# Turned scores of tiles 3 to 6 computed from stacked 128-row operands built by DMA in the reused space of two weight staging buffers

A Trainium2 kernel in raw Bass, reviewed for correctness before it was run.

## The reference

~~~python
import numpy as np
import jax
import jax.numpy as jnp
def _softmax(x, axis=-1):
    return jax.nn.softmax(x, axis=axis)
def _gelu(x):
    return jax.nn.gelu(x, approximate=True)
def _silu(x):
    return jax.nn.silu(x)
def _sigmoid(x):
    return jax.nn.sigmoid(x)
def _layernorm(x, axis=-1, eps=1e-05):
    m = jnp.mean(x, axis=axis, keepdims=True)
    v = jnp.var(x, axis=axis, keepdims=True)
    return (x - m) / jnp.sqrt(v + eps)
def _scatter_add(tgt, idx, src, axis=0):
    return tgt.at[idx].add(src)
def _segment_sum(src, seg, n):
    return jax.ops.segment_sum(src, seg, n)
kernel_name = 'mk_xattn_ffn_d1_seqx_r8_f614dd'
def setup_inputs(seed: int=0):
    np.random.seed(seed)
    _w = jnp.asarray
    def _rec_inputs():
        import jax
        import jax.numpy as jnp
        _rk = jax.random.key(seed)
        x = -0.0003929 + 0.9999 * jax.random.normal(jax.random.fold_in(_rk, 1), (16, 64, 512), jnp.float32)
        _lenS = 64 - jax.random.randint(jax.random.fold_in(_rk, 7), (16,), 0, max(1, 64 // 4) + 1, jnp.int32)
        _lenS2 = 64 - jax.random.randint(jax.random.fold_in(_rk, 8), (16,), 0, max(1, 64 // 4) + 1, jnp.int32)
        _ctx_4096P = jax.random.normal(jax.random.fold_in(_rk, 11), (16, 16, 512), jnp.float32)
        _ctx_4096c = jax.random.dirichlet(jax.random.fold_in(_rk, 511), 0.3 * jnp.ones((16,), jnp.float32), (16, 64))
        _ctx_4096t = jnp.einsum('bsk,bkd->bsd', _ctx_4096c, _ctx_4096P)
        _ctx_4096t = _ctx_4096t * jax.lax.rsqrt(jnp.mean(jnp.square(_ctx_4096t)) + 1e-12) * 0.953939
        ctx_4096 = 2.81802e-05 + 1.00001 * (_ctx_4096t + 0.3 * jax.random.normal(jax.random.fold_in(_rk, 611), (16, 64, 512), jnp.float32))
        itok_BxS2_0_2047 = jax.random.randint(jax.random.fold_in(_rk, 12), (16, 64), 0, 256, jnp.int32)
        return (x, ctx_4096, itok_BxS2_0_2047)
    x, ctx_4096, itok_BxS2_0_2047 = _rec_inputs()
    def _L0_xattn_setup():
        import jax, jax.numpy as jnp
        import numpy as np
        HIDDEN = 512
        N_HEADS = 32
        N_KV_HEADS = 8
        HEAD_DIM = HIDDEN // N_HEADS
        N_REP = N_HEADS // N_KV_HEADS
        ROPE_THETA = 10000.0
        B, S = (2, 256)
        def _rotate_half(x):
            x1, x2 = jnp.split(x, 2, axis=-1)
            return jnp.concatenate((-x2, x1), axis=-1)
        def _rope_cos_sin(position_ids):
            inv_freq = 1.0 / ROPE_THETA ** (jnp.arange(0, HEAD_DIM, 2, dtype=jnp.float32) / HEAD_DIM)
            freqs = position_ids[..., None].astype(jnp.float32) * inv_freq
            emb = jnp.concatenate((freqs, freqs), axis=-1)
            return (jnp.cos(emb)[:, None, :, :], jnp.sin(emb)[:, None, :, :])
        key = jax.random.key(seed)
        ks = jax.random.split(key, 9)
        sc = 1.0 / np.sqrt(HIDDEN)
        query = jax.random.normal(ks[0], (B, S, HIDDEN), jnp.float32)
        key_t = jax.random.normal(ks[1], (B, S, HIDDEN), jnp.float32)
        value = jax.random.normal(ks[2], (B, S, HIDDEN), jnp.float32)
        position_ids = jnp.sort(jax.random.randint(ks[3], (B, S), 0, S), axis=-1)
        Wq = jax.random.normal(ks[4], (HIDDEN, N_HEADS * HEAD_DIM), jnp.float32) * sc
        Wk = jax.random.normal(ks[5], (HIDDEN, N_KV_HEADS * HEAD_DIM), jnp.float32) * sc
        Wv = jax.random.normal(ks[6], (HIDDEN, N_KV_HEADS * HEAD_DIM), jnp.float32) * sc
        Wo = jax.random.normal(ks[7], (N_HEADS * HEAD_DIM, HIDDEN), jnp.float32) * sc
        return {'query': query, 'key': key_t, 'value': value, 'position_ids': position_ids, 'Wq': Wq, 'Wk': Wk, 'Wv': Wv, 'Wo': Wo}
    _L0_xattn_all = _L0_xattn_setup()
    _L0_xattn_in = {k: v for k, v in _L0_xattn_all.items() if k in ('Wq', 'Wk', 'Wv', 'Wo')}
    del _L0_xattn_all
    def _L0_ffn_setup():
        import jax, jax.numpy as jnp
        import numpy as np
        IN_F = 512
        OUT_F = 512
        RANK = 8
        NUM_EXPERTS = 64
        TOP_K = 16
        ROUTER_DIM = 16
        ALPHA = 32
        SCALING = ALPHA / TOP_K
        BOTTLENECK = NUM_EXPERTS * RANK
        key = jax.random.key(seed)
        ks = jax.random.split(key, 5)
        x = jax.random.normal(ks[0], (4, 512, IN_F), dtype=jnp.float32)
        bound_a = float(np.sqrt(6.0 / IN_F))
        A_w = jax.random.uniform(ks[1], (BOTTLENECK, IN_F), jnp.float32, -bound_a, bound_a)
        B_w = jax.random.normal(ks[2], (OUT_F, BOTTLENECK), dtype=jnp.float32) * 0.02
        Wq_w = jax.random.normal(ks[3], (ROUTER_DIM, IN_F), dtype=jnp.float32) * 0.02
        keys = jax.random.normal(ks[4], (NUM_EXPERTS, ROUTER_DIM), dtype=jnp.float32) * 0.01
        return {'x': x, 'A_w': A_w, 'B_w': B_w, 'Wq_w': Wq_w, 'keys': keys}
    _L0_ffn_all = _L0_ffn_setup()
    _L0_ffn_in = {k: v for k, v in _L0_ffn_all.items() if k in ('A_w', 'B_w', 'Wq_w', 'keys')}
    del _L0_ffn_all
    return {'x': x, 'ctx_4096': ctx_4096, 'itok_BxS2_0_2047': itok_BxS2_0_2047, 'L0_xattn_Wq': _L0_xattn_in['Wq'], 'L0_xattn_Wk': _L0_xattn_in['Wk'], 'L0_xattn_Wv': _L0_xattn_in['Wv'], 'L0_xattn_Wo': _L0_xattn_in['Wo'], 'L0_ffn_A_w': _L0_ffn_in['A_w'], 'L0_ffn_B_w': _L0_ffn_in['B_w'], 'L0_ffn_Wq_w': _L0_ffn_in['Wq_w'], 'L0_ffn_keys': _L0_ffn_in['keys']}
def reference(x, ctx_4096, itok_BxS2_0_2047, L0_xattn_Wq, L0_xattn_Wk, L0_xattn_Wv, L0_xattn_Wo, L0_ffn_A_w, L0_ffn_B_w, L0_ffn_Wq_w, L0_ffn_keys):
    import jax
    import jax.numpy as jnp
    def _L0_xattn_ref(query, key, value, position_ids, Wq, Wk, Wv, Wo):
        import jax, jax.numpy as jnp
        import numpy as np
        HIDDEN = 512
        N_HEADS = 32
        N_KV_HEADS = 8
        HEAD_DIM = HIDDEN // N_HEADS
        N_REP = N_HEADS // N_KV_HEADS
        ROPE_THETA = 10000.0
        B, S = (2, 256)
        def _rotate_half(x):
            x1, x2 = jnp.split(x, 2, axis=-1)
            return jnp.concatenate((-x2, x1), axis=-1)
        def _rope_cos_sin(position_ids):
            inv_freq = 1.0 / ROPE_THETA ** (jnp.arange(0, HEAD_DIM, 2, dtype=jnp.float32) / HEAD_DIM)
            freqs = position_ids[..., None].astype(jnp.float32) * inv_freq
            emb = jnp.concatenate((freqs, freqs), axis=-1)
            return (jnp.cos(emb)[:, None, :, :], jnp.sin(emb)[:, None, :, :])
        nb, q_len, _ = query.shape
        q = jnp.einsum('bse,ef->bsf', query, Wq).reshape(nb, q_len, N_HEADS, HEAD_DIM).transpose(0, 2, 1, 3)
        k = jnp.einsum('bse,ef->bsf', key, Wk).reshape(nb, q_len, N_KV_HEADS, HEAD_DIM).transpose(0, 2, 1, 3)
        v = jnp.einsum('bse,ef->bsf', value, Wv).reshape(nb, q_len, N_KV_HEADS, HEAD_DIM).transpose(0, 2, 1, 3)
        cos, sin = _rope_cos_sin(position_ids)
        q = q * cos + _rotate_half(q) * sin
        k = k * cos + _rotate_half(k) * sin
        k = jnp.repeat(k, N_REP, axis=1)
        v = jnp.repeat(v, N_REP, axis=1)
        scale = 1.0 / jnp.sqrt(jnp.asarray(HEAD_DIM, q.dtype))
        scores = jnp.einsum('bhqd,bhkd->bhqk', q, k) * scale
        probs = jax.nn.softmax(scores, axis=-1)
        ctx = jnp.einsum('bhqk,bhkd->bhqd', probs, v)
        ctx = ctx.transpose(0, 2, 1, 3).reshape(nb, q_len, N_HEADS * HEAD_DIM)
        return jnp.einsum('bsf,fe->bse', ctx, Wo)
    def _L0_ffn_ref(x, A_w, B_w, Wq_w, keys):
        import jax, jax.numpy as jnp
        import numpy as np
        IN_F = 512
        OUT_F = 512
        RANK = 8
        NUM_EXPERTS = 64
        TOP_K = 16
        ROUTER_DIM = 16
        ALPHA = 32
        SCALING = ALPHA / TOP_K
        BOTTLENECK = NUM_EXPERTS * RANK
        q = jnp.einsum('bsd,rd->bsr', x, Wq_w)
        scores = jnp.einsum('bsr,er->bse', q, keys)
        top_vals, top_idx = jax.lax.top_k(scores, TOP_K)
        top_w = jax.nn.softmax(top_vals, axis=-1)
        gate = jnp.sum(jax.nn.one_hot(top_idx, NUM_EXPERTS, dtype=top_w.dtype) * top_w[..., None], axis=-2)
        z = jnp.einsum('bsd,nd->bsn', x, A_w)
        z = z.reshape(*z.shape[:-1], NUM_EXPERTS, RANK)
        z_gated = (z * gate[..., None]).reshape(*z.shape[:-2], BOTTLENECK)
        out = jnp.einsum('bsn,on->bso', z_gated, B_w) * SCALING
        return out
    x = x + _L0_xattn_ref(_layernorm(x, axis=-1), ctx_4096, ctx_4096, itok_BxS2_0_2047, L0_xattn_Wq, L0_xattn_Wk, L0_xattn_Wv, L0_xattn_Wo)
    x = x + _L0_ffn_ref(_layernorm(x, axis=-1), L0_ffn_A_w, L0_ffn_B_w, L0_ffn_Wq_w, L0_ffn_keys)
    return x
_drawn_inputs = setup_inputs
def setup_inputs(seed=0):
    import zlib
    import numpy as np
    out = dict(_drawn_inputs(seed))
    spreads = {}
    factors = {}
    for name, (base, spread) in spreads.items():
        noise = np.random.default_rng([zlib.crc32(name.encode()), seed]).standard_normal(out[name].shape)
        drawn = base * np.exp(spread * noise) if base else spread * noise
        out[name] = jnp.asarray(drawn.astype(out[name].dtype))
    for name, factor in factors.items():
        out[name] = (out[name] * factor).astype(out[name].dtype)
    return out
~~~

## The kernel before

This version passed the check below.

Parts that the change does not touch are left out, as marked.

~~~python
import numpy as np
import concourse.bass as bass
from concourse import mybir
from contextlib import ExitStack
F32 = mybir.dt.float32
F32R = mybir.dt.float32r
I32 = mybir.dt.int32
ALU = mybir.AluOpType
ACT = mybir.ActivationFunctionType
AX = mybir.AxisListType
P = 128
BATCH = 64
D = 512
DK = D // P
HD = 16
KVH = 8
REP = 4
RAW = 2
RAW_Q = 1
FIRST = 3
DIRECT = 4
LATE = 3
XN = 6
PAIRS = KVH // 2
HALF_H = KVH // 2
ROWS = P // 2
QUAD = P // 4
KV = KVH * HD
E = 64
RANK = 8
TOP = 16
ROUTER = 16
AM = E + D
HALF = AM // 2
Z0 = HALF - E
TOKENS = 1024
T = TOKENS // P
J = HD // 2
EPS = 1e-5
SCALE = float(HD) ** -0.5
GATE_SCALE = 32 / TOP
STEPS = 12
WARM = 9
TAKEN = -3.0e38
MAGIC = 1.5 * 2.0 ** 23
TWO_PI = 2 * np.pi
PI_A = float(np.round(TWO_PI * 2 ** 8) / 2 ** 8)
PI_B = float(np.round((TWO_PI - PI_A) * 2 ** 20) / 2 ** 20)
PI_C = float(np.float32(TWO_PI - PI_A - PI_B))
PI_LOW = float(np.nextafter(np.float32(np.pi), np.float32(0)))
def build(nc, x, xT, cT, pos, wq, wqT, wkv, wo, aT, router, bT, out):
    ctx = ExitStack()
    with ctx:
        def sb(name, shape, dt=F32):
            return ctx.enter_context(nc.sbuf_tensor(name, shape, dt))
        def pb(name, shape):
            return ctx.enter_context(nc.psum_tensor(name, shape, F32))
        def sem(name):
            return ctx.enter_context(nc.semaphore(name))
        x_sb = sb("x_sb", [P, XN, D])
        cT_in = sb("cT_in", [P, 2, DK, P])
        wq_sb = sb("wq_sb", [P, DK, D])
        wkv_sb = sb("wkv_sb", [P, DK, 2 * KV])
        pos_sb = sb("pos_sb", [P, T], I32)
        wq_hi, wq_lo = sb("wq_hi", [P, DK, D], F32R), sb("wq_lo", [P, DK, D], F32R)
        wkv_hi, wkv_lo = sb("wkv_hi", [P, DK, 2 * KV], F32R), sb("wkv_lo", [P, DK, 2 * KV], F32R)
        wo_hi, wo_lo = sb("wo_hi", [P, REP, D], F32R), sb("wo_lo", [P, REP, D], F32R)
        am_hi, am_lo = sb("am_hi", [P, DK, AM], F32R), sb("am_lo", [P, DK, AM], F32R)
        b_hi, b_lo = sb("b_hi", [P, DK, D], F32R), sb("b_lo", [P, DK, D], F32R)
        am_sb = sb("am_sb", [P, DK, AM])
        late = sb("late", [P, REP, D])
        wo_sb, x2, z_sb, zg = late[:], late[:, 0:2, :], late[:, 2, :], late[:, 3, :]
        b_sb = sb("b_sb", [P, DK, D])
        warm = sb("warm", [P, D], mybir.dt.bfloat16)
        ident = sb("ident", [P, P])
        head_mask = sb("head_mask", [P, KVH])
        half_mask = sb("half_mask", [P, HALF_H])
        pick = sb("pick", [P, PAIRS, 2, 2, 2])
        pick_sum = sb("pick_sum", [P, 2, 2])
        sel = sb("sel", [P, 2, P], F32R)
        freq = sb("freq", [P, J])
        preload = sb("preload", [P, 2])
        half_pi = sb("half_pi", [P, 1])
        neg_half = sb("neg_half", [P, 1])
        pos_f = sb("pos_f", [P, T])
        ang = sb("ang", [P, T, J])
        turns = sb("turns", [P, T, J])
        rem = sb("rem", [P, 3, T, J])
        abs_r = sb("abs_r", [P, T, J])
        cs, cs_q = sb("cs", [P, T, 2 * HD]), sb("cs_q", [P, 2 * HD])
        sums = sb("sums", [P, DK])
# ... lines 92 to 101 left out
        kT_hi, kT_lo = sb("kT_hi", [P, P], F32R), sb("kT_lo", [P, P], F32R)
        qT_hi = sb("qT_hi", [P, 2, 2, REP, BATCH], F32R)
        qT_lo = sb("qT_lo", [P, 2, 2, REP, BATCH], F32R)
        k_bd_hi = sb("k_bd_hi", [P, 2, 2, HALF_H, BATCH], F32R)
        k_bd_lo = sb("k_bd_lo", [P, 2, 2, HALF_H, BATCH], F32R)
        v_bd = sb("v_bd", [P, 2, 2, PAIRS, 2 * HD])
        m_split = sb("m_split", [P, 2, PAIRS, 2, 2 * KVH], F32R)
        mT = sb("mT", [P, 2, P], F32R)
        eT = sb("eT", [P, PAIRS, 2, REP * BATCH])
        router_sb = eT[:, 0].rearrange("p b n -> p (b n)")[:, 0:P + E]
        o_s, inv_late = sb("o_s", [P, 2, HD, 2, HD]), sb("inv_late", [P, 2, HD])
        o_t, o_n = sb("o_t", [P, HD, 2, HD]), sb("o_n", [P, D])
        oT_hi = sb("oT_hi", [P, REP, 2, BATCH], F32R)
        oT_lo = sb("oT_lo", [P, REP, 2, BATCH], F32R)
        x2_sum, x2_mean = sb("x2_sum", [P, 1]), sb("x2_mean", [P, 1])
        x2_c = sb("x2_c", [P, D])
        bn2, mv2, ve2, rstd2 = sb("bn2", [P, 6]), sb("mv2", [P, 2]), sb("ve2", [P, 1]), sb("rstd2", [P, 1])
        x2T_hi, x2T_lo = sb("x2T_hi", [P, DK, P], F32R), sb("x2T_lo", [P, DK, P], F32R)
        s_sb, s_a, s_b = sb("s_sb", [P, E]), sb("s_a", [P, E]), sb("s_b", [P, E])
        top_a, top_b = sb("top_a", [P, 8]), sb("top_b", [P, 8])
        neg_max, e_sum, e_inv, g_scale = (sb(n, [P, 1]) for n in ("neg_max", "e_sum", "e_inv", "g_scale"))
        e_sb, e_top, gate = sb("e_sb", [P, E]), sb("e_top", [P, E]), sb("gate", [P, E])
        zT_hi, zT_lo = sb("zT_hi", [P, DK, P], F32R), sb("zT_lo", [P, DK, P], F32R)
        res = sb("res", [P, D])
        ps_s = pb("ps_s", [P, 4, D])
        neg_top = ps_s[:, 2, 0:4 * KVH].rearrange("p (b h r) -> p b h r", b=2, r=2)
        ps_w0, ps_w1 = pb("ps_w0", [P, D]), pb("ps_w1", [P, D])
        ps_t = pb("ps_t", [P, 2, D])
        ps_t0, ps_t1 = ps_t[:, 0, :], ps_t[:, 1, :]
        k_a = ps_w1[:, 2 * KV:3 * KV]
        def late_tile(t):
            return LATE <= t < T - 2
        def o_bank(t):
            return ps_t if late_tile(t) else ps_s[:, 0:2, :]
        ROUTE = ps_s[:, :, 0:E]
        def z_bank(t, half):
            if t == T - 1:
                return ps_s[:, half, 0:HALF]
            if half == 0 or t < T - 4:
                return ps_w1[:, 0:HALF]
            return ps_w0[:, 0:HALF] if t == T - 4 else ps_s[:, 3, 0:HALF]
        def x2_of(t):
            return (x2[:, 0, :], x2[:, 1, :], wq_sb[:, 0, :])[t % 3]
        SUMS = ps_t1[:]
        def wqT_of(k):
            return (xT_raw[:].rearrange("p k q -> p (k q)"), res[:], z_sb, zg)[k]
        def inv_of(t):
            if t >= T - 2:
                return inv_late[:]
            return (ps_t1 if late_tile(t) else ps_s[:, 0, :])[:, 0:2 * HD].rearrange("p (h u) -> p h u", h=2)
        def x2T_of(t):
            return (x2T_hi, x2T_lo) if t < T - 1 else (xT_hi, xT_lo)
        def zT_of(t):
            return (xT_hi, xT_lo) if t == T - 2 else (zT_hi, zT_lo)
        def x2T_bank(t):
            return ps_t0 if t == T - 1 or late_tile(t + 1) else ps_t1
        def y_bank(t):
            if late_tile(t):
                return ps_t0
            return ps_w1[:] if t < T - 1 else ps_s[:, 2, :]
        def qT_bank(t):
            return ps_t1 if t > LATE else ps_t0
        def xhT_bank(t):
            return ps_t1 if t == 1 or t > FIRST else ps_t0
        def kT_bank(t):
            if t > LATE + 1:
                return ps_w1[:, 3 * P:4 * P]
            return (ps_t1 if t < FIRST else ps_t0)[:, 0:P]
        def mT_bank(t):
            return ps_s[:, 3, 0:2 * P]
        def up_of(t):
# ... lines 173 to 184 left out
        warm_ok, ident_ok, mask_ok, pick_ok = sem("warm_ok"), sem("ident_ok"), sem("mask_ok"), sem("pick_ok")
        sel_ok, const_ok, mask_step = sem("sel_ok"), sem("const_ok"), sem("mask_step")
        v_ones = sem("v_ones")
        rope_step, cs_ok = sem("rope_step"), sem("cs_ok")
        wq_h, wq_l, wkv_h, wkv_l, wkv_l_late = (sem(n) for n in ("wq_h", "wq_l", "wkv_h", "wkv_l", "wkv_l_late"))
        wo_h, wo_l, am_h, am_l, b_h, b_l = (sem(n) for n in ("wo_h", "wo_l", "am_h", "am_l", "b_h", "b_l"))
        route_ps, route_ok = sem("route_ps"), sem("route_ok")
        stat1, rstd1_ok, shift1_ok = sem("stat1"), sem("rstd1_ok"), sem("shift1_ok")
        xh_ok, xhT_ps = sem("xh_ok"), sem("xhT_ps")
        x_raw_ok, x_hi_ok, x_lo_ok = sem("x_raw_ok"), sem("x_hi_ok"), sem("x_lo_ok")
        c_hi_ok, c_lo_ok = sem("c_hi_ok"), sem("c_lo_ok")
        kv_ps, q_ps = sem("kv_ps"), sem("q_ps")
        k_rot, v_st_ok = sem("k_rot"), sem("v_st_ok")
        q_rot, q_r_ok = sem("q_rot"), sem("q_r_ok")
        kT_ps, kT_hi_ok, kT_lo_ok = sem("kT_ps"), sem("kT_hi_ok"), sem("kT_lo_ok")
        qT_ps, qT_hi_ok, qT_lo_ok = sem("qT_ps"), sem("qT_hi_ok"), sem("qT_lo_ok")
        k_bd_ok, v_bd_ok = sem("k_bd_ok"), sem("v_bd_ok")
        s_ps, max_ok, m_hi_ok, m_lo_ok = sem("s_ps"), sem("max_ok"), sem("m_hi_ok"), sem("m_lo_ok")
        m_ps, mT_ok, sT_ps, exp_ok = sem("m_ps"), sem("mT_ok"), sem("sT_ps"), sem("exp_ok")
        o_ps, o_step, o_ok = sem("o_ps"), sem("o_step"), sem("o_ok")
        oT_hi_ok, oT_lo_ok = sem("oT_hi_ok"), sem("oT_lo_ok")
        y_ps, x2_ok, mean2_ok, x2_c_ok = sem("y_ps"), sem("x2_ok"), sem("mean2_ok"), sem("x2_c_ok")
        stat2, rstd2_ok = sem("stat2"), sem("rstd2_ok")
        x2T_ps, x2T_hi_ok, x2T_lo_ok = sem("x2T_ps"), sem("x2T_hi_ok"), sem("x2T_lo_ok")
        z_ps, s_ok, z_ok = sem("z_ps"), sem("s_ok"), sem("z_ok")
        top_step, e_ok, zg_ok = sem("top_step"), sem("e_ok"), sem("zg_ok")
        zT_ps, zT_hi_ok, zT_lo_ok = sem("zT_ps"), sem("zT_hi_ok"), sem("zT_lo_ok")
        up_ps, res_ok, stored = sem("up_ps"), sem("res_ok"), sem("stored")
        block = ctx.enter_context(nc.Block())
        @block.sync
        def _(sp):
            def load_x(t):
                if t >= XN:
                    sp.wait_ge(x2_ok, t - XN + 1)
                sp.dma_start(x_sb[:, t % XN, :], x[t]).then_inc(ld_x[t], 16)
            def load_xT(t):
                if t == DIRECT:
                    sp.wait_ge(wq_sum_ok, 1)
                else:
                    sp.wait_ge(x_lo_ok, t - RAW_Q)
                sp.dma_start(xT_raw[:], xT[t]).then_inc(ld_xT[t], 16)
            def load_wqT(k):
                if k == 0:
                    sp.wait_ge(q_ps, RAW)
                elif k == 2:
                    sp.wait_ge(wo_l, REP)
                sp.dma_start(wqT_of(k), wqT[:, k, :]).then_inc(ld_wqT[k], 16)
            def load_c(t):
                if t >= 2:
                    sp.wait_ge(kv_ps, t - 1)
                sp.dma_start(cT_in[:, t % 2], cT[t]).then_inc(ld_c[t], 16)
            def store(t):
                sp.wait_ge(res_ok, t + 1)
                sp.dma_start(out[t], res[:]).then_inc(stored, 16)
            load_x(0)
            for half in range(2):
                ks = slice(2 * half, 2 * half + 2)
                sp.dma_start(wkv_sb[:, ks, :], wkv[half]).then_inc(ld_wkv[half], 16)
            for k in range(DK):
                sp.dma_start(wq_sb[:, k, :], wq[k]).then_inc(ld_wq[k], 16)
            load_x(1)
            load_c(1)
            sp.dma_start(router_sb[:], router).then_inc(ld_router, 16)
            sp.dma_start(wo_sb, wo).then_inc(ld_wo, 16)
            load_x(2)
            load_c(2)
            sp.dma_start(am_sb[:, :, E:AM], aT).then_inc(ld_am, 16)
            load_x(3)
            load_c(3)
            sp.dma_start(b_sb[:], bT).then_inc(ld_b, 16)
            load_x(4)
            load_x(5)
            load_wqT(0)
            load_wqT(1)
            load_c(4)
            load_wqT(2)
            load_wqT(3)
            load_x(6)
            load_xT(4)
            load_c(5)
            load_x(7)
            load_xT(5)
            load_c(6)
            store(0)
            load_xT(6)
            load_c(7)
            store(1)
            load_xT(7)
            for t in range(2, T - 1):
                store(t)
            for half in range(2):
                cols = slice(D // 2 * half, D // 2 * (half + 1))
                sp.wait_ge(res_ok, T + half)
                sp.dma_start(out[T - 1][:, cols], x2_c[:, cols]).then_inc(stored, 16)
            sp.wait_ge(stored, 16 * T + 16)
        @block.gpsimd
        def _(pool):
            def split_lo(lo, raw, hi, high, low, k):
                pool.wait_ge(high, k + 1)
                pool.tensor_tensor(lo[:, k, :], raw[:, k, :], hi[:, k, :].bitcast(F32),
                                   ALU.subtract).then_inc(low, 1)
            def deviation1(t):
                pool.wait_ge(stat1, 3 * t + 3)
                if t >= 1:
                    pool.wait_ge(xh_ok, min(t, DIRECT))
                if t > DIRECT:
                    pool.wait_ge(cs_q_ok, t - DIRECT)
# ... lines 292 to 317 left out
            def k_blocks(t, n):
                bd, kT, ok = ((k_bd_hi, kT_hi, kT_hi_ok), (k_bd_lo, kT_lo, kT_lo_ok))[n]
                pool.wait_ge(ok, t + 1)
                if t >= 2:
                    pool.wait_ge(sT_ps, t - 1)
                pool.tensor_tensor(
                    bd[:, t % 2],
                    kT[:].bitcast(F32).rearrange("p (b q) -> p b q", b=2).unsqueeze(2)
                    .broadcast_to([P, 2, HALF_H, BATCH]),
                    half_mask[:].unsqueeze(1).unsqueeze(3).broadcast_to([P, 2, HALF_H, BATCH]),
                    ALU.mult).then_inc(k_bd_ok, 1)
            def o_low(t):
                pool.wait_ge(oT_hi_ok, t + 1)
# ... lines 331 to 455 left out
        def _(act):
            act.dma_start(pos_sb[:], pos).then_inc(ld_pos, 16)
            act.dma_start(cT_in[:, 0], cT[0]).then_inc(ld_c[0], 16)
            def split_hi(hi, raw, high, k):
                act.activation(hi[:, k, :], raw[:, k, :], ACT.Copy).then_inc(high, 1)
            def c_high(t):
                act.wait_ge(ld_c[t], 16)
                if t > RAW:
                    act.wait_ge(kv_ps, t)
                    act.wait_ge(c_lo_ok, t - RAW)
                act.activation(cT_hi[:], cT_in[:, t % 2], ACT.Copy).then_inc(c_hi_ok, 1)
            def normalise(t):
                act.wait_ge(shift1_ok, t)
                act.wait_ge(xhT_ps, t)
                act.activation(xh[:], x_sb[:, t % XN, :], ACT.Identity, scale=rstd1[:], bias=shift1[:]).then_inc(xh_ok, 1)
            def x_high(t):
# ... lines 472 to 476 left out
                else:
                    act.wait_ge(ld_xT[t], 16)
                    raw = xT_raw[:]
                act.activation(xT_hi[:], raw, ACT.Copy).then_inc(x_hi_ok, 1)
            def wq_sum(k):
                act.wait_ge(ld_wqT[k], 16)
                act.activation(wqT_of(k), wqT_of(k), ACT.Identity, scale=-1.0, accum_out=sums[:, k:k + 1])\
                   .then_inc(wq_sum_ok, 1)
            def sums_out():
                act.wait_ge(sums_ps, 1)
                act.activation(neg_sums[:], SUMS, ACT.Copy).then_inc(sums_ok, 1)
            def values_out(t):
                act.wait_ge(kv_ps, t + 1)
                if t < FIRST:
                    act.wait_ge(k_rot, 3 * t + 3)
                if t >= 1:
                    act.wait_ge(v_bd_ok, 4 * t)
                act.activation(v_st[:], ps_w1[:, KV:2 * KV], ACT.Copy).then_inc(v_st_ok, 1)
            def value_blocks(t):
                act.wait_ge(v_st_ok, t + 1)
                if t >= 2:
                    act.wait_ge(o_ps, t - 1)
                else:
                    act.wait_ge(v_ones, 1)
                for b in range(2):
                    for h in range(2):
                        act.activation(
                            v_bd[BATCH * h:BATCH * (h + 1), t % 2, b, :, HD * h:HD * (h + 1)],
                            v_st[BATCH * b:BATCH * (b + 1), :]
                            .rearrange("p (g h d) -> p g h d", g=PAIRS, h=2)[:, :, h, :],
                            ACT.Copy).then_inc(v_bd_ok, 1)
            def k_high(t):
                act.wait_ge(kT_ps, t + 1)
                if t >= 1:
                    act.wait_ge(k_bd_ok, 2 * t)
                act.activation(kT_hi[:], kT_bank(t), ACT.Copy).then_inc(kT_hi_ok, 1)
            def q_high(t):
                act.wait_ge(qT_ps, t + 1)
                if t >= 2:
                    act.wait_ge(sT_ps, t - 1)
                act.activation(qT_hi[:, t % 2].rearrange("p b r q -> p r b q"),
                               qT_bank(t)[:].rearrange("p (r b q) -> p r b q", r=REP, b=2),
                               ACT.Copy).then_inc(qT_hi_ok, 1)
            def m_out(t):
                act.wait_ge(m_ps, t + 1)
                if t >= 1:
                    act.wait_ge(sT_ps, t)
                act.activation(mT[:], mT_bank(t).rearrange("p (r q) -> p r q", r=2), ACT.Copy)\
                   .then_inc(mT_ok, 1)
            def exps(t, c):
                act.wait_ge(sT_ps, t + 1)
                if t >= 1:
                    act.wait_ge(o_ps, t)
                act.activation(eT[:, c].rearrange("p b n -> p (b n)"), ps_s[:, c, :], ACT.Exp)\
                   .then_inc(exp_ok, 1)
            def o_high(t):
                act.wait_ge(o_ok, t + 1)
                if t >= 1:
                    act.wait_ge(y_ps, t)
                    act.wait_ge(oT_lo_ok, t)
                act.activation(oT_hi[:], o_n[:].rearrange("p (b r q) -> p r b q", b=2, r=REP), ACT.Copy)\
                   .then_inc(oT_hi_ok, 1)
            def x2_centre(t):
                act.wait_ge(mean2_ok, t + 1)
                if t >= 1:
                    act.wait_ge(x2T_ps, t)
                act.activation(x2_c[:], x2_of(t), ACT.Identity, bias=x2_mean[:]).then_inc(x2_c_ok, 1)
            def x2_high(t):
                act.wait_ge(x2T_ps, t + 1)
                if t >= 1:
                    act.wait_ge(z_ps, 2 * t if t < T - 1 else 2 * T - 4)
                act.activation(x2T_of(t)[0][:], x2T_bank(t)[:].rearrange("p (k q) -> p k q", k=DK), ACT.Copy)\
                   .then_inc(x2T_hi_ok, 1)
            def expert_scores(t):
                act.wait_ge(z_ps, 2 * t + 1)
                if t >= 1:
                    act.wait_ge(top_step, STEPS * t)
                    act.wait_ge(zg_ok, t)
                act.activation(s_sb[:], z_bank(t, 0)[:, 0:E], ACT.Copy).then_inc(s_ok, 1)
            def z_first(t):
                act.activation(z_sb[:, 0:Z0], z_bank(t, 0)[:, E:HALF], ACT.Copy).then_inc(z_ok, 1)
            def z_second(t):
                act.wait_ge(z_ps, 2 * t + 2)
                act.activation(z_sb[:, Z0:D], z_bank(t, 1), ACT.Copy).then_inc(z_ok, 1)
            def expert_exps(t):
                act.wait_ge(s_ok, t + 1)
# ... lines 563 to 579 left out
            def first():
# ... lines 581 to 605 left out
                act.wait_ge(route_ps, 1)
                act.activation(am_sb[:, :, 0:E], ROUTE, ACT.Copy).then_inc(route_ok, 1)
                value_blocks(0)
                values_out(1)
# ... lines 610 to 745 left out
        def _(dve):
# ... lines 747 to 762 left out
            def x_low(t):
                dve.wait_ge(x_hi_ok, t - RAW_Q + 1)
                dve.tensor_tensor(xT_lo[:], xhT_bank(t)[:].rearrange("p (k q) -> p k q", k=DK),
                                  xT_hi[:].bitcast(F32), ALU.subtract).then_inc(x_lo_ok, 1)
            def table(at, t, n):
                return cs[:, t, at:at + HD].rearrange("p (s j) -> p s j", s=2).unsqueeze(1)\
                    .broadcast_to([P, n, 2, J])
            def table_q(at, t, n):
                return cs_q[:, at:at + HD].rearrange("p (s j) -> p s j", s=2).unsqueeze(1)\
                    .broadcast_to([P, n, 2, J])
# ... lines 773 to 785 left out
            def k_low(t):
                dve.wait_ge(kT_hi_ok, t + 1)
                if t >= 1:
                    dve.wait_ge(k_bd_ok, 2 * t)
                dve.tensor_tensor(kT_lo[:], kT_bank(t), kT_hi[:].bitcast(F32), ALU.subtract)\
                   .then_inc(kT_lo_ok, 1)
            def rotate_q(t):
                H = REP * KVH
# ... lines 794 to 809 left out
            def q_low(t):
                dve.wait_ge(qT_hi_ok, t + 1)
                dve.tensor_tensor(qT_lo[:, t % 2].rearrange("p b r q -> p r b q"),
                                  qT_bank(t)[:].rearrange("p (r b q) -> p r b q", r=REP, b=2),
                                  qT_hi[:, t % 2].bitcast(F32).rearrange("p b r q -> p r b q"),
                                  ALU.subtract).then_inc(qT_lo_ok, 1)
            def top(t, b):
                dve.wait_ge(s_ps, 2 * t + b + 1)
                if t >= 1 and b == 0:
                    dve.wait_ge(m_lo_ok, t)
                for half in range(2):
                    if b == 0 and half == 1:
                        dve.wait_ge(max_ok, 4 * t + 1)
                    dve.tensor_reduce(neg_top[:, b, HALF_H * half:HALF_H * (half + 1), :],
                                      ps_s[:, 2 * (1 - b) + half, :].rearrange("p (r h k) -> p h r k", r=2, h=HALF_H),
                                      AX.X, ALU.max, negate=True).then_inc(max_ok, 1)
            def m_parts(t):
                raw = neg_top.rearrange("p b h r -> p r (b h)").unsqueeze(2)\
# ... lines 828 to 835 left out
            def attend(t, meanwhile=lambda: None):
# ... lines 837 to 842 left out
                for h in range(2):
                    mm = dve.reciprocal(inv_of(t)[:, h, :], o_s[:, h, :, 1 - h, 0])
                mm.then_inc(o_step, 1)
                dve.wait_ge(o_step, n + 2)
                for h in range(2):
                    mm = dve.tensor_tensor(o_t[:, :, h, :], o_s[:, h, :, h, :],
                                           inv_of(t)[:, h, :].unsqueeze(2).broadcast_to([P, HD, HD]), ALU.mult)
                mm.then_inc(o_step, 1)
                dve.wait_ge(o_step, n + 3)
                if t >= 1:
# ... lines 853 to 945 left out
            def first():
# ... lines 947 to 957 left out
                dve.tensor_tensor(ang[:], pos_f[:].unsqueeze(2).broadcast_to([P, T, J]),
                                  freq[:].unsqueeze(1).broadcast_to([P, T, J]), ALU.mult).then_inc(rope_step, 1)
                dve.wait_ge(rope_step, 2)
                dve.tensor_scalar(turns[:], ang[:], float(1 / TWO_PI), MAGIC, ALU.mult, ALU.add)\
# ... lines 962 to 980 left out
                dve.wait_ge(pick_ok, 2)
                dve.reduce_sum(pick_sum[:], pick[:].rearrange("p c j b h -> p b h c j"), AX.XY).then_inc(sel_ok, 1)
                dve.wait_ge(sel_ok, 1)
                dve.tensor_copy(sel[:].rearrange("p b (h k) -> p b h k", h=2),
                                pick_sum[:].unsqueeze(3).broadcast_to([P, 2, 2, BATCH])).then_inc(sel_ok, 1)
                split_lo(wkv_lo, wkv_sb, wkv_hi, wkv_h, wkv_l_late, 3)
                dve.wait_ge(cs_ok, 4)
# ... lines 988 to 990 left out
                H = REP * KVH
# ... lines 992 to 1105 left out
        def _(pe):
# ... lines 1107 to 1139 left out
            def kv_low(t):
                pe.wait_ge(c_lo_ok, t - RAW + 1)
                low_part(ps_w1[:, 0:2 * KV], chunk(cT_lo), wkv_hi, slice(0, 2 * KV)).then_inc(kv_ps, 1)
            def project_kv(t):
                kv_high(t)
# ... lines 1145 to 1155 left out
            def sum_columns():
                pe.wait_ge(wq_sum_ok, DK)
                for k in range(DK):
                    mm = pe.transpose(SUMS[:, P * k:P * (k + 1)], sums[:, k:k + 1].broadcast_to([P, P]), ident[:])
                mm.then_inc(sums_ps, 1)
            def q_high_part(t, chunks):
                pe.wait_ge(wq_l, chunks[-1] + 1)
# ... lines 1163 to 1165 left out
            def q_low_part(t, chunks):
                pe.wait_ge(x_lo_ok, t - RAW_Q + 1)
                low_part(ps_w0[:], chunk(xT_lo), wq_hi, slice(0, D), chunks)
            def turn_q(t):
                pe.wait_ge(q_r_ok, t + 1)
                pe.wait_ge(kT_lo_ok, t + 1)
                turn(qT_bank(t), q_r, REP).then_inc(qT_ps, 1)
            def scores(t, b):
                pe.wait_ge(qT_hi_ok, t + 1)
                pe.wait_ge(qT_lo_ok, t + 1)
                pe.wait_ge(k_bd_ok, 2 * t + 2)
                if t >= 1:
                    if b == 0 or late_tile(t - 1):
                        pe.wait_ge(exp_ok, 4 * t)
                    else:
                        pe.wait_ge(o_step, 3 * t if t < T - 1 else 3 * t - 2)
                for rp in range(2):
                    for n, (q, k) in enumerate(((qT_hi, k_bd_hi), (qT_hi, k_bd_lo), (qT_lo, k_bd_hi))):
                        for half in range(2):
                            rows = slice(ROWS * half, ROWS * (half + 1))
                            mm = pe.matmul(ps_s[:, 2 * (1 - b) + half, 2 * P * rp:2 * P * (rp + 1)],
                                           q[rows, t % 2, b, 2 * rp:2 * rp + 2, :].rearrange("p r q -> p (r q)"),
                                           k[rows, t % 2, b].rearrange("p h k -> p (h k)"),
                                           start=(n == 0), stop=(n == 2))
                mm.then_inc(s_ps, 1)
            def turn_m(t):
                pe.wait_ge(m_lo_ok, t + 1)
                for rp in range(2):
                    mm = pe.transpose(mT_bank(t)[:, P * rp:P * (rp + 1)],
                                      m_split[:, rp].bitcast(F32).rearrange("p c j n -> p (c j n)"), ident[:])
                mm.then_inc(m_ps, 1)
            def turned_scores(t):
                pe.wait_ge(mT_ok, t + 1)
                for b in range(2):
                    for n, (k, q) in enumerate(((k_bd_hi, qT_hi), (k_bd_lo, qT_hi), (k_bd_hi, qT_lo))):
                        for c in range(PAIRS):
                            rows = slice(QUAD * c, QUAD * (c + 1))
                            pe.matmul(ps_s[:, c, 2 * P * b:2 * P * (b + 1)],
                                      k[rows, t % 2, b, 2 * (c % 2):2 * (c % 2) + 2, :].rearrange("p h k -> p (h k)"),
                                      q[rows, t % 2, b].rearrange("p r q -> p (r q)"),
                                      start=(n == 0), stop=False)
                    for c in range(PAIRS):
                        rows = slice(QUAD * c, QUAD * (c + 1))
                        mm = pe.matmul(ps_s[:, c, 2 * P * b:2 * P * (b + 1)], sel[rows, b, :],
                                       mT[rows].rearrange("p r q -> p (r q)"), start=False, stop=True)
                mm.then_inc(sT_ps, 1)
            def values(t):
                pe.wait_ge(exp_ok, 4 * t + 4)
                pe.wait_ge(v_bd_ok, 4 * t + 4)
                for b in range(2):
                    for c in range(PAIRS):
                        for h in range(2):
                            rows = slice(ROWS * h, ROWS * (h + 1))
                            mm = pe.matmul(o_bank(t)[QUAD * c:QUAD * (c + 1), h, 2 * P * b:2 * P * (b + 1)],
                                           v_bd[rows, t % 2, b, c, :], eT[rows, c, b, :], start=True, stop=True)
                mm.then_inc(o_ps, 1)
            def out_high(t):
                if t == 0:
                    pe.wait_ge(wo_l, REP)
                pe.wait_ge(oT_hi_ok, t + 1)
                high_part(y_bank(t), lambda k: oT_hi[:, k].rearrange("p b q -> p (b q)"), wo_hi, wo_lo, slice(0, D))
            def out_low_part(t, chunks):
                pe.wait_ge(oT_lo_ok, t + 1)
                return low_part(y_bank(t), lambda k: oT_lo[:, k].rearrange("p b q -> p (b q)"), wo_hi, slice(0, D),
                                chunks)
            def out_low(t):
# ... lines 1232 to 1240 left out
            def down_high(t, half, chunks=range(DK)):
                if t == 0:
                    pe.wait_ge(am_l, DK)
                pe.wait_ge(x2T_hi_ok, t + 1)
                high_part(z_bank(t, half), chunk(x2T_of(t)[0]), am_hi, am_lo, slice(HALF * half, HALF * (half + 1)),
# ... lines 1246 to 1253 left out
            def turn_zg(t):
                pe.wait_ge(zg_ok, t + 1 if t < T - 1 else T + 1)
                turn(ps_t1, zg, DK).then_inc(zT_ps, 1)
            def up_high(t, chunks=range(DK)):
                if t == 0:
                    pe.wait_ge(b_l, DK)
                pe.wait_ge(zT_hi_ok, t + 1)
                high_part(up_of(t), chunk(zT_of(t)[0]), b_hi, b_lo, slice(0, D), chunks)
            def up_low(t):
                pe.wait_ge(zT_lo_ok, t + 1)
                low_part(up_of(t), chunk(zT_of(t)[1]), b_hi, slice(0, D)).then_inc(up_ps, 1)
            def raw_kv(t, chunks=range(DK)):
                pe.wait_ge(ld_c[t], 16)
# ... lines 1267 to 1275 left out
            def first():
# ... lines 1277 to 1284 left out
                for k in range(DK):
                    pe.wait_ge(ld_wq[k], 16)
                    mm = raw_q(0, k)
                mm.then_inc(q_ps, 1)
                turn_k(0)
                raw_kv(1).then_inc(kv_ps, 1)
# ... lines 1291 to 1294 left out
                for k in range(DK):
                    rows = slice(QUAD * k, QUAD * (k + 1))
                    mm = pe.matmul(ROUTE[:, k, :], router_sb[rows, 0:P], router_sb[rows, P:P + E], start=True, stop=True)
                mm.then_inc(route_ps, 1)
                q_high_part(1, [0, 1])
                q_low_part(1, [0])
# ... lines 1301 to 1305 left out
                project_q(1, [2, 3]).then_inc(q_ps, 1)
                pe.wait_ge(qT_lo_ok, 1)
                turn_xh(2)
                turn_m(0)
                kv_high(2)
            def second():
                pe.wait_ge(sel_ok, 2)
                turned_scores(0)
                kv_low(2)
# ... lines 1315 to 1320 left out
                project_q(2, [3]).then_inc(q_ps, 1)
                pe.wait_ge(qT_lo_ok, 2)
                turn_xh(3)
                scores(1, 0)
# ... lines 1325 to 1330 left out
            def step(i):
# ... lines 1332 to 1373 left out
                if f >= 0:
                    up_low(f)
                    turn_q(p)
                else:
                    pe.wait_ge(x2T_lo_ok, i)
                    sum_columns()
            def late_step(i):
# ... lines 1381 to 1385 left out
                pe.wait_ge(res_ok, f)
                project_q(p, [0, 1])
                pe.wait_ge(qT_lo_ok, n + 1)
                pe.wait_ge(x2T_lo_ok, f + 1)
                values(i)
                scores(n, 0)
                scores(n, 1)
                pe.wait_ge(z_ok, 2 * f + 1)
                project_down(f, 1)
                project_q(p, [2, 3]).then_inc(q_ps, 1)
                pe.wait_ge(z_ok, 2 * f + 2)
                project_kv(p)
                out_high(i)
                turn_zg(f)
                pe.wait_ge(v_st_ok, p + 1)
                turn_k(p)
                out_low(i)
                pe.wait_ge(q_rot, 2 * p + 2)
                up_high(f)
                turn_m(n)
                up_low(f)
                pe.wait_ge(x2_ok, i + 1)
                turn_x2(g)
                turn_q(p)
            def last():
                l, m, a, z = T - 1, T - 2, T - 3, T - 4
                turned_scores(m)
                pe.wait_ge(x2_ok, m)
                pe.wait_ge(kT_lo_ok, T)
                project_down(z, 0)
                pe.wait_ge(res_ok, z)
                pe.wait_ge(q_rot, 2 * T)
                project_down(z, 1)
                pe.wait_ge(qT_lo_ok, T)
                turn_x2(a)
                values(m)
                scores(l, 0)
                pe.wait_ge(z_ok, 2 * z + 1)
                down_high(a, 0, [0])
# ... lines 1425 to 1429 left out
                pe.wait_ge(z_ok, 2 * z + 2)
                up_high(z, [0])
                pe.wait_ge(qT_lo_ok, T)
                turn_m(l)
                up_high(z, [1])
                turned_scores(l)
                up_high(z, [2, 3])
                up_low(z)
                values(l)
                pe.wait_ge(z_ok, 2 * a + 1)
                project_out(m)
                project_down(a, 1)
                out_high(l)
                pe.wait_ge(zT_lo_ok, z + 1)
                turn_x2(m)
                out_low(l)
                pe.wait_ge(x2_ok, l)
                project_down(m, 0)
                pe.wait_ge(x2T_lo_ok, m + 1)
                turn_zg(a)
                pe.wait_ge(mT_ok, T)
                turn_x2(l)
                pe.wait_ge(z_ok, 2 * a + 2)
                project_down(m, 1)
                pe.wait_ge(o_step, 3 * T - 2)
                project_down(l, 0)
                project_down(l, 1)
                pe.wait_ge(zT_lo_ok, a + 1)
                turn_zg(m)
                pe.wait_ge(res_ok, z + 1)
                up_high(a)
                up_low(a)
                pe.wait_ge(zT_lo_ok, m + 1)
                pe.wait_ge(z_ok, 2 * m + 1)
                up_high(m)
                turn_zg(l)
                up_low(m)
                pe.wait_ge(res_ok, a + 1)
                pe.wait_ge(x2T_lo_ok, T)
                pe.wait_ge(zT_hi_ok, T)
                for half in range(2):
                    cols = slice(D // 2 * half, D // 2 * (half + 1))
                    high_part(up_bank(half), chunk(zT_hi), b_hi, b_lo, cols)
                    pe.wait_ge(zT_lo_ok, T)
# ... lines 1474 to 1481 left out
def kernel(x, ctx_4096, itok_BxS2_0_2047, L0_xattn_Wq, L0_xattn_Wk, L0_xattn_Wv, L0_xattn_Wo,
           L0_ffn_A_w, L0_ffn_B_w, L0_ffn_Wq_w, L0_ffn_keys):
    import concourse.bacc as bacc
    from concourse.bass_utils import run_bass_kernel_spmd
    def rows(w):
        return w.reshape(DK, P, -1).transpose(1, 0, 2)
    def halves(w):
# ... lines 1489 to 1513 left out
    ins = [nc.dram_tensor(n, a.shape, mybir.dt.from_np(a.dtype), kind="ExternalInput").ap()
           for n, a in arrays.items()]
    out = nc.dram_tensor("out", (T, P, D), F32, kind="ExternalOutput").ap()
# ... lines 1517 to 1520 left out
~~~

## The change

For the tiles in `STACKED`, the four 32-row products that form the turned scores (hi·hi, lo·hi, hi·lo and the selected maximum) are laid one above another on the partitions, so that a single 128-row float32r matmul per pair and batch replaces them. `k_stack` and `q_stack` take over the space of `am_sb` and `b_sb` once the weight splits are done. SP gathers the K, Q and `sel` quadrants by DMA, and ScalarE writes the turned maxima straight into the last quadrant of `q_stack`, one batch at a time, so that PE can begin on batch 0 early.

~~~diff
--- before.py
+++ after.py
@@ -17,8 +17,9 @@
 REP = 4
 RAW = 2
 RAW_Q = 1
 FIRST = 3
+STACKED = (3, 4, 5, 6)
 DIRECT = 4
 LATE = 3
 XN = 6
 PAIRS = KVH // 2
@@ -66,12 +67,17 @@
         wkv_hi, wkv_lo = sb("wkv_hi", [P, DK, 2 * KV], F32R), sb("wkv_lo", [P, DK, 2 * KV], F32R)
         wo_hi, wo_lo = sb("wo_hi", [P, REP, D], F32R), sb("wo_lo", [P, REP, D], F32R)
         am_hi, am_lo = sb("am_hi", [P, DK, AM], F32R), sb("am_lo", [P, DK, AM], F32R)
         b_hi, b_lo = sb("b_hi", [P, DK, D], F32R), sb("b_lo", [P, DK, D], F32R)
-        am_sb = sb("am_sb", [P, DK, AM])
+        with nc.sbuf_tensor("am_sb", [P, DK, AM], F32) as am_sb:
+            pass
+        k_stack = sb("k_stack", [P, 2, PAIRS, 2, 2 * BATCH], F32R)
+        sb("am_rest", [P, DK * AM - 2 * PAIRS * 2 * 2 * BATCH])
         late = sb("late", [P, REP, D])
         wo_sb, x2, z_sb, zg = late[:], late[:, 0:2, :], late[:, 2, :], late[:, 3, :]
-        b_sb = sb("b_sb", [P, DK, D])
+        with nc.sbuf_tensor("b_sb", [P, DK, D], F32) as b_sb:
+            pass
+        q_stack = sb("q_stack", [P, PAIRS, 2, REP * BATCH], F32R)
         warm = sb("warm", [P, D], mybir.dt.bfloat16)
         ident = sb("ident", [P, P])
         head_mask = sb("head_mask", [P, KVH])
         half_mask = sb("half_mask", [P, HALF_H])
@@ -133,8 +139,10 @@
             return LATE <= t < T - 2
         def o_bank(t):
             return ps_t if late_tile(t) else ps_s[:, 0:2, :]
         ROUTE = ps_s[:, :, 0:E]
+        def mT_count(t):
+            return t + 1 + sum(1 for s in STACKED if s <= t)
         def z_bank(t, half):
             if t == T - 1:
                 return ps_s[:, half, 0:HALF]
             if half == 0 or t < T - 4:
@@ -209,8 +217,11 @@
         z_ps, s_ok, z_ok = sem("z_ps"), sem("s_ok"), sem("z_ok")
         top_step, e_ok, zg_ok = sem("top_step"), sem("e_ok"), sem("zg_ok")
         zT_ps, zT_hi_ok, zT_lo_ok = sem("zT_ps"), sem("zT_hi_ok"), sem("zT_lo_ok")
         up_ps, res_ok, stored = sem("up_ps"), sem("res_ok"), sem("stored")
+        st_q = {t: sem(f"st_q{t}") for t in STACKED}
+        st_k = {t: sem(f"st_k{t}") for t in STACKED}
+        st_sel = sem("st_sel")
         block = ctx.enter_context(nc.Block())
         @block.sync
         def _(sp):
             def load_x(t):
@@ -232,8 +243,38 @@
             def load_c(t):
                 if t >= 2:
                     sp.wait_ge(kv_ps, t - 1)
                 sp.dma_start(cT_in[:, t % 2], cT[t]).then_inc(ld_c[t], 16)
+            def stack_sel():
+                sp.wait_ge(am_l, DK)
+                sp.wait_ge(sel_ok, 2)
+                for s in range(2):
+                    for c in range(PAIRS):
+                        rows = slice(QUAD * c, QUAD * (c + 1))
+                        sp.dma_start(k_stack[3 * QUAD:P, s, c].bitcast(F32),
+                                     sel[rows].bitcast(F32))\
+                          .then_inc(st_sel, 16)
+            def stack_k(t):
+                sp.wait_ge(k_bd_ok, 2 * t + 2)
+                if t - 2 in STACKED:
+                    sp.wait_ge(sT_ps, t - 1)
+                for c in range(PAIRS):
+                    rows, at = slice(QUAD * c, QUAD * (c + 1)), 2 * (c % 2)
+                    for n, part in enumerate((k_bd_hi, k_bd_lo, k_bd_hi)):
+                        sp.dma_start(k_stack[QUAD * n:QUAD * (n + 1), t % 2, c].bitcast(F32),
+                                     part[rows, t % 2, :, at:at + 2, :].bitcast(F32).rearrange("p b h k -> p b (h k)"))\
+                          .then_inc(st_k[t], 16)
+            def stack_q(t):
+                sp.wait_ge(qT_lo_ok, t + 1)
+                if t - 1 in STACKED:
+                    sp.wait_ge(sT_ps, t)
+                else:
+                    sp.wait_ge(b_l, DK)
+                for c in range(PAIRS):
+                    rows = slice(QUAD * c, QUAD * (c + 1))
+                    for n, part in enumerate((qT_hi, qT_hi, qT_lo)):
+                        sp.dma_start(q_stack[QUAD * n:QUAD * (n + 1), c].bitcast(F32).rearrange("p b n -> p (b n)"),
+                                     part[rows, t % 2].bitcast(F32).rearrange("p b r q -> p (b r q)")).then_inc(st_q[t], 16)
             def store(t):
                 sp.wait_ge(res_ok, t + 1)
                 sp.dma_start(out[t], res[:]).then_inc(stored, 16)
             load_x(0)
@@ -261,17 +302,27 @@
             load_wqT(3)
             load_x(6)
             load_xT(4)
             load_c(5)
+            stack_sel()
             load_x(7)
             load_xT(5)
+            stack_k(3)
+            stack_q(3)
             load_c(6)
+            stack_k(4)
             store(0)
             load_xT(6)
+            stack_q(4)
             load_c(7)
+            stack_k(5)
             store(1)
             load_xT(7)
-            for t in range(2, T - 1):
+            stack_q(5)
+            stack_k(6)
+            store(2)
+            stack_q(6)
+            for t in range(3, T - 1):
                 store(t)
             for half in range(2):
                 cols = slice(D // 2 * half, D // 2 * (half + 1))
                 sp.wait_ge(res_ok, T + half)
@@ -520,8 +571,16 @@
             def m_out(t):
                 act.wait_ge(m_ps, t + 1)
                 if t >= 1:
                     act.wait_ge(sT_ps, t)
+                if t in STACKED:
+                    if t - 1 not in STACKED:
+                        act.wait_ge(b_l, DK)
+                    for b in range(2):
+                        act.activation(q_stack[3 * QUAD:P, :, b, :],
+                                       mT_bank(t)[3 * QUAD:P, :].unsqueeze(1).broadcast_to([QUAD, PAIRS, 2 * P]),
+                                       ACT.Copy).then_inc(mT_ok, 1)
+                    return
                 act.activation(mT[:], mT_bank(t).rearrange("p (r q) -> p r q", r=2), ACT.Copy)\
                    .then_inc(mT_ok, 1)
             def exps(t, c):
                 act.wait_ge(sT_ps, t + 1)
@@ -1193,10 +1252,23 @@
                 for rp in range(2):
                     mm = pe.transpose(mT_bank(t)[:, P * rp:P * (rp + 1)],
                                       m_split[:, rp].bitcast(F32).rearrange("p c j n -> p (c j n)"), ident[:])
                 mm.then_inc(m_ps, 1)
+            def stacked_scores(t):
+                pe.wait_ge(st_q[t], 16 * 3 * PAIRS)
+                pe.wait_ge(st_k[t], 16 * 3 * PAIRS)
+                pe.wait_ge(st_sel, 16 * 2 * PAIRS)
+                for b in range(2):
+                    pe.wait_ge(mT_ok, mT_count(t) - 1 + b)
+                    for c in range(PAIRS):
+                        mm = pe.matmul(ps_s[:, c, 2 * P * b:2 * P * (b + 1)], k_stack[:, t % 2, c, b, :],
+                                       q_stack[:, c, b, :], start=True, stop=True)
+                mm.then_inc(sT_ps, 1)
             def turned_scores(t):
-                pe.wait_ge(mT_ok, t + 1)
+                if t in STACKED:
+                    stacked_scores(t)
+                    return
+                pe.wait_ge(mT_ok, mT_count(t))
                 for b in range(2):
                     for n, (k, q) in enumerate(((k_bd_hi, qT_hi), (k_bd_lo, qT_hi), (k_bd_hi, qT_lo))):
                         for c in range(PAIRS):
                             rows = slice(QUAD * c, QUAD * (c + 1))
@@ -1400,10 +1472,11 @@
                 pe.wait_ge(v_st_ok, p + 1)
                 turn_k(p)
                 out_low(i)
                 pe.wait_ge(q_rot, 2 * p + 2)
-                up_high(f)
+                up_high(f, [0, 1])
                 turn_m(n)
+                up_high(f, [2, 3])
                 up_low(f)
                 pe.wait_ge(x2_ok, i + 1)
                 turn_x2(g)
                 turn_q(p)
@@ -1446,9 +1519,9 @@
                 pe.wait_ge(x2_ok, l)
                 project_down(m, 0)
                 pe.wait_ge(x2T_lo_ok, m + 1)
                 turn_zg(a)
-                pe.wait_ge(mT_ok, T)
+                pe.wait_ge(mT_ok, mT_count(T - 1))
                 turn_x2(l)
                 pe.wait_ge(z_ok, 2 * a + 2)
                 project_down(m, 1)
                 pe.wait_ge(o_step, 3 * T - 2)
~~~

## The check

The check is the build for the chip, then a run in the instruction-level simulator with its race detector on. The run must end, and the outputs must be finite and agree with the reference within bounds. The ways it can end:

A. it passes
B. a data race: two accesses to the same memory (SBUF, PSUM or DRAM) that nothing orders, a PSUM bank conflict among them
C. a semaphore race: a wait that different increments can meet, or an increment or clear that is not ordered with a wait and can change what the wait sees
D. deadlock or hang: instructions wait on each other for ever, whether the build finds the cycle, the simulator stops, or the run times out
E. NaN or inf turns up in an output or on the way
F. wrong values: finite, but they differ from the reference by more than the check allows
G. a read of memory that was never written or still holds another tile's data, or an access out of bounds
H. the build refuses the kernel: no space, an operand or instruction that the hardware rules do not allow, or a check of the builder such as low-precision accumulation
I. the chip stops the program with an error

## The review, before the run

**Least trusted: the turned-maximum bank in `stacked_scores`.** `mT_bank(t)` is `ps_s[:, 3, 0:2 * P]`, that is bank 3, columns 0 to 255.

- Before the change, one activation read that bank. PE waited `mT_ok, t + 1` before any score matmul, so the bank was free to overwrite.
- Now `m_out` reads the bank twice, once per `b`. Each read covers `mT_bank(t)[3 * QUAD:P, :]` and each increments `mT_ok`.
- PE waits `mT_ok, mT_count(t) - 1 + b` inside the loop over `b`.

Take t = 3. Tiles 0 to 2 leave `mT_ok` at 3, and `mT_count(3)` is 4 + 1 = 5. At b = 0 PE waits for 4, so only the first activation has finished. PE then runs c = 0, 1, 2 and 3.

The c = 3 matmul writes `ps_s[:, c, 2 * P * b:2 * P * (b + 1)]`, which is `ps_s[:, 3, 0:256]` on all 128 partitions. That is the memory the second activation still reads on partitions 96 to 127. The wait for 5 comes only at b = 1, after this write, and no other semaphore stands between the two.

Timing does not hide it. The second activation produces 4 × 256 = 1024 elements per partition, nearly a microsecond at one element per cycle. PE needs only three short matmuls before it reaches c = 3.

This is an unordered read and write of the same bytes. It is also TensorE against ScalarE on one bank and quadrant, which the Trainium skill's PSUM page describes as a collision that is not arbitrated. It recurs for t = 4 (waits of 6 and 7), 5 and 6. On values, the batch 1 rows of `q_stack` could hold scores in place of maxima.

**Reuse of `am_sb` and `b_sb`: safe.**
- Sizes match: 2048 + 256 = 4 × 576 floats, and 4 × 2 × 256 = 2048 floats.
- `stack_sel` waits `am_l, DK`. Each low split follows its high split, so the raw reads are over. Later `stack_k` calls follow on the same SP stream.
- `stack_q(3)` and `m_out(3)` each wait `b_l, DK`.

**Stack contents: safe.**
- K quadrants are hi, lo, hi, sel against Q quadrants hi, hi, lo, mT, the same terms as before.
- The slot `at = 2 * (c % 2)` matches the old slice.
- Using quadrant 3 of the turned maxima for every pair is right if `m_parts` repeats them over `c`. The `unsqueeze(2)` and the old use of `mT[rows]` agree with that.

**DMA counts: safe.**
- K and Q issue 12 DMAs each, 192 = `16 * 3 * PAIRS`. `sel` issues 8, 128 = `16 * 2 * PAIRS`.
- Each wait is for the full total of its own semaphore.

**Reuse while in flight: safe.**
- `k_blocks(t)` and `q_high(t)` wait `sT_ps, t - 1`. That increment follows PE's wait on `st_k` and `st_q`, so the DMA reads have finished.
- `stack_k(t)` waits for tile t − 2's matmuls, and `stack_q(t)` and `m_out(t)` wait for tile t − 1's.

**SP order and deadlock: none found.**
- `stack_k(4)` ahead of `store(0)` needs K blocks from the step that also makes result 0.
- `stack_q(6)` needs `sT_ps` 6, which does not depend on `store(3)`.
- `stack_k(6)` ahead of `store(2)` needs only work from the step before result 3 is written.

**Accumulation: safe.** Each stacked matmul is `start=True, stop=True`, so clearing the bank's bits at b = 1 cannot lose a batch 0 sum.

**`mT_ok` elsewhere.** The visible wait in `last` became `mT_count(T - 1)`, which is 12 and matches 8 + 4 increments.

**Build.** Bitcasting both DMA sides to F32 avoids a cast on SP, which the skill's DMA page reserves for the GpSimd queue. A small risk remains that the builder refuses float32r matmul operands written as F32.

Chances: A 6%, B 83%, C 2%, D 2%, E 1%, F 2%, G 1%, H 2%, I 1%.

Forecast: B.

## The result

The version failed with a data race.

~~~text
PsumBankConflict: PSUM bank conflict (core 0): PE WRITE(ps_s) and the earlier Activation READ(ps_s) both use PSUM bank 3, partitions 96-127, and nothing orders them: the earlier instruction is Activation instruction #110 and engine PE is only synchronized with Activation instructions through #109. Two engines may not access one 2048-byte PSUM bank within the same 32-partition quadrant at the same time, reads included and whether or not their bytes overlap (here partitions 96-127 on Activation and 0-127 on PE): the bank is one single-ported RAM per partition and the hardware does not arbitrate. On trn2 the NEFF runs to completion and NRT reports TRAINIUM_NC_ERROR_TYPE_PSUM_COLLISION (NRT_EXEC_COMPLETED_WITH_ERR, code 1004), a colliding read can return corrupted data and a colliding Activation or DVE write is mostly dropped; measured for every pairing of a PE write, an Activation read or write and a DVE read or write in one block, clean across quadrants and across banks. Order the two with a semaphore wait, or put them on different banks. (neuron-cc's scheduler fences such pairs, in a pass concourse does not run; Tile serializes the accesses to each PSUM bank.)
Prior Instruction I-758 : ACT Activation out=[dt.float32r@q_stack_set+196864:[[2048, 32], [512, 4], [1, 256]]] in=[dt.float32@ps_s_set+198144:[[2048, 32], [0, 4], [1, 256]], 0, 1, 0] func=ActivationFunctionType.Copy  update:S[mT_ok]++1
Current Instruction I-2476 :  PE Matmult out=[dt.float32@ps_s_set+1536:[[2048, 128], [1, 256]]] in=[dt.float32r@q_stack_set+1536:[[2048, 128], [1, 256]], dt.float32r@k_stack_set+1792:[[2048, 128], [1, 128]]] start_tensor_calc=True stop_tensor_calc=True tile_size=(128, 128) tile_position=(0, 0) 
~~~

## The repair

A later version passed the same check. Against the failing version:

~~~diff
--- before.py
+++ after.py
@@ -1252,20 +1252,21 @@
                 for rp in range(2):
                     mm = pe.transpose(mT_bank(t)[:, P * rp:P * (rp + 1)],
                                       m_split[:, rp].bitcast(F32).rearrange("p c j n -> p (c j n)"), ident[:])
                 mm.then_inc(m_ps, 1)
             def stacked_scores(t):
                 pe.wait_ge(st_q[t], 16 * 3 * PAIRS)
                 pe.wait_ge(st_k[t], 16 * 3 * PAIRS)
                 pe.wait_ge(st_sel, 16 * 2 * PAIRS)
                 for b in range(2):
-                    pe.wait_ge(mT_ok, mT_count(t) - 1 + b)
                     for c in range(PAIRS):
+                        if b == 0 and c in (0, PAIRS - 1):
+                            pe.wait_ge(mT_ok, mT_count(t) - (c == 0))
                         mm = pe.matmul(ps_s[:, c, 2 * P * b:2 * P * (b + 1)], k_stack[:, t % 2, c, b, :],
                                        q_stack[:, c, b, :], start=True, stop=True)
                 mm.then_inc(sT_ps, 1)
             def turned_scores(t):
                 if t in STACKED:
                     stacked_scores(t)
                     return
                 pe.wait_ge(mT_ok, mT_count(t))
                 for b in range(2):
~~~

## Why

**The lines.** For a stacked tile, `m_out` reads the turned maxima twice. Both activations take `mT_bank(t)[3 * QUAD:P, :]`, and `mT_bank(t)` is `ps_s[:, 3, 0:2 * P]`. Each ends with `.then_inc(mT_ok, 1)`. The two differ only in destination, `q_stack[3 * QUAD:P, :, b, :]`.

On PE, `stacked_scores` waits `pe.wait_ge(mT_ok, mT_count(t) - 1 + b)` once per batch. That orders the reads of `q_stack`, because batch b's matmuls need only batch b's activation. It does not order the release of PSUM bank 3. The batch 0 matmul with c = 3 writes `ps_s[:, c, 2 * P * b:2 * P * (b + 1)]`, which is `ps_s[:, 3, 0:256]`: the maxima that batch 1's activation may still have to read.

**The counts, with t = 3.** Tiles 0 to 2 each add 1 to `mT_ok`. The two activations of tile 3 take it to 4 and 5, and `mT_count(3)` is 5. At b = 0 PE waits for 4. It then issues c = 0 to 3 and asks for 5 only at b = 1, after the matmul that overwrites bank 3.

The other waits do not help. `m_ps` orders PE's transposes before the reads, which is the opposite direction. `st_q`, `st_k` and `st_sel` count DMAs. Before the change there was a single read, and PE waited for it ahead of every turned-score matmul of the tile.

**The message.** Rows of `q_stack` and `ps_s` are 2048 elements per partition.
- The activation writes `q_stack` at 196864 = 96 × 2048 + 256, so partition 96, batch 1. It reads `ps_s` at 198144 = 96 × 2048 + 1536, so bank 3 from column 0.
- The matmul writes `ps_s` at 1536, which is bank 3. It reads `q_stack` at 1536 = 3 × 512, so c = 3, b = 0. It reads `k_stack` at 1792 = 1024 + 3 × 256, so `t % 2` is 1, c = 3, b = 0.

So the pair is batch 1's activation against batch 0's last matmul. The message has PE synchronized through Activation #109 and the reader at #110. That fits two adjacent activations of one `m_out` call, with PE having waited for the first only.

**The repair.** It removes the per-batch wait and puts two waits inside batch 0, through `pe.wait_ge(mT_ok, mT_count(t) - (c == 0))`. Before c = 0 PE waits for `mT_count(t) - 1`, so batch 0's rows of `q_stack` are ready. Before c = `PAIRS - 1` it waits for `mT_count(t)`, so both reads of bank 3 are over when the first write to that bank is issued.

Batch 1 needs no further wait: PE runs in program order, and the full count already covers batch 1's rows of `q_stack`. The matmuls c = 0, 1 and 2 write banks 0 to 2, so they may still run beside the second activation.

This is a cure. It adds the missing write-after-read edge and still lets three of batch 0's four matmuls start early. Every changed line of the repair serves it. The stacking DMAs, the reuse of the staging buffers and the split `up_high(f, [0, 1])` / `up_high(f, [2, 3])` stay as they were in the version that passed.

**Not settled.** The offsets show that t is odd, so 3 or 5. Tile 3 runs the same lines first, but the message does not name the trip. The run stopped at the conflict, so no wrong output value was shown.

## On a chip

It can do harm on a chip whenever the two overlap in time. The Trainium skill's PSUM page says that a TensorE write against a ScalarE read of one bank and quadrant is not arbitrated, ends with status 1004 and can give the reader wrong data; by the code the bytes are also the same, so batch 1 could read scores as maxima. No chip run is shown.

## The review in hindsight

The review named the fault, the place and the letter. The deciding step was to treat `mT_ok` as doing two jobs: announcing that `q_stack` rows are ready, and releasing the PSUM bank they came from. It resolved `mT_bank(t)` to bank 3, columns 0 to 255, and then asked which matmul writes those columns first. "The wait for 5 comes only at b = 1, after this write" is the condition that the tool reported, down to partitions 96 to 127 and c = 3 of batch 0.

One remark went beyond what is shown: "three short matmuls" sets a float32r matmul's length against the activation's without a figure for the former. The verdict did not need it, since the missing order alone is the fault.

The small doubt it kept about float32r operands written as F32 was closed by the later version, which passed the same check with those operands.

## What to carry to other kernels

When one read of a PSUM bank is split into several so that a consumer can start early, list what the old single wait protected: the data handed over and the right to overwrite the source bank. Each may need its own count. Find the first later access to the source bank by each other engine and check that, by that point in its program order, the engine is synchronized with the last reader, by its own wait or through another engine's. Judge the overlap by bank and 32-partition quadrant; a wait that is right for the SBUF destination need not cover the PSUM source.
